# A change to a kernel

A Trainium2 kernel in raw Bass. Each change is traced through the code before it is run; then its result is given, and at the end why.

## The inputs

From the reference program:

~~~python
kernel_name = 'mk_dlrm_tower_d1_rec_r8_ce9ed8'
~~~

The reference program's inputs, by name, type and shape:

~~~text
dense_ctx: float32 [1024, 16]
ids: int32 [1024, 39]
tbl_0: float32 [1250, 16]
tbl_1: float32 [12500, 16]
tbl_2: float32 [12500, 16]
tbl_3: float32 [125000, 16]
tbl_4: float32 [1000, 16]
tbl_5: float32 [1000, 16]
tbl_6: float32 [12500, 16]
tbl_7: float32 [12500, 16]
tbl_8: float32 [125000, 16]
tbl_9: float32 [1000, 16]
tbl_10: float32 [1250, 16]
tbl_11: float32 [1000, 16]
tbl_12: float32 [1000, 16]
tbl_13: float32 [1250, 16]
tbl_14: float32 [125000, 16]
tbl_15: float32 [1250, 16]
tbl_16: float32 [125000, 16]
tbl_17: float32 [1000, 16]
tbl_18: float32 [1000, 16]
tbl_19: float32 [125000, 16]
tbl_20: float32 [12500, 16]
tbl_21: float32 [125000, 16]
tbl_22: float32 [12500, 16]
tbl_23: float32 [12500, 16]
tbl_24: float32 [1250, 16]
tbl_25: float32 [1250, 16]
tbl_26: float32 [12500, 16]
tbl_27: float32 [125000, 16]
tbl_28: float32 [1000, 16]
tbl_29: float32 [125000, 16]
tbl_30: float32 [1250, 16]
tbl_31: float32 [1250, 16]
tbl_32: float32 [125000, 16]
tbl_33: float32 [1250, 16]
tbl_34: float32 [1250, 16]
tbl_35: float32 [12500, 16]
tbl_36: float32 [125000, 16]
tbl_37: float32 [12500, 16]
tbl_38: float32 [12500, 16]
W_top1: float32 [400, 512]
b_top1: float32 [512]
W_top2: float32 [512, 256]
b_top2: float32 [256]
W_top3: float32 [256, 1]
L0_rec_W0: float32 [128, 1521]
L0_rec_b0: float32 [128]
L0_rec_W1: float32 [128, 4992]
L0_rec_b1: float32 [128]
L0_rec_W2: float32 [128, 4992]
L0_rec_b2: float32 [128]
~~~

## The kernel

This version passes the check below.

~~~python
from contextlib import ExitStack
import concourse.bass as bass
from concourse import mybir
P = 128
B, F, D, H = 1024, 39, 16, 128
TILES = B // P
GB = P // D
GPT = P // GB
SHIFTS = (F + 1) // 2
WRAP = F + SHIFTS - 1
SPK = P // F
KR = SPK * F
KT = -(-SHIFTS // SPK)
KLAST = (SHIFTS - (KT - 1) * SPK) * F
QG = 4
QUARTERS = GPT // QG
QC = QG * P
LAYOUTS = SHIFTS + SPK
NDENSE, N1, N2 = 16, 512, 256
FJ = F + 1
JC = 4
CHUNKS = -(-F // JC)
DVE_CHUNKS = [1, 3, 5, 7]
ACT_CHUNKS = [0, 2, 4, 6, 8, 9]
DC, AC = len(DVE_CHUNKS), len(ACT_CHUNKS)
ACT_BANKS = 3
SLOTS = 4
STEPS = DC * JC
POOL_STEPS = AC - 1
PARTS = 2 + JC
PAIR = 2
PPT = GPT // PAIR
ZLEAD, XLEAD = 4, 3
L0_PLACES = [(0, 3), (0, 4), (0, 6), (0, 8), (0, 9), (1, 0), (1, 1)]
X_ONE_PLACES = [(7, 1), (7, 8), (8, 5), (9, 1)]
X_F_PLACES = [(7, 1), (8, 0), (8, 4), (9, 1)]
EARLY = 21
GATHER_PLACES = [1, 3, 5]
XT = 6
F32 = mybir.dt.float32
F32R = mybir.dt.float32r
I32 = mybir.dt.int32
ALU = mybir.AluOpType
ACT = mybir.ActivationFunctionType
AX_X = mybir.AxisListType.X
def wait(eng, sem, t, per_tile, n):
    if isinstance(t, int) and t * per_tile + n <= 0:
        return
    eng.wait_ge(sem, t * per_tile + n)
def chunk_j(c):
    return range(JC * c, min(JC * c + JC, F))
def dlrm_cin_kernel(nc, tables, ids, dense_t, w0a, w0b, b0, w1_t, b1, w2_t, b2,
                    wt1, bt1, wt2, bt2, wt3, identity, row_mask, out):
    ctx = ExitStack()
    with ctx:
        def sb(name, shape, dt=F32):
            return ctx.enter_context(nc.sbuf_tensor(name, shape, dt))
        def pb(name):
            return ctx.enter_context(nc.psum_tensor(name, [P, 512], F32))
        def sem(name):
            return ctx.enter_context(nc.semaphore(name))
        w1_hi = sb("w1_hi", [P, F * H], F32R)
        w1_lo = sb("w1_lo", [P, F * H], F32R)
        w2 = sb("w2", [P, F, H])
        w0_hi = sb("w0_hi", [KR, KT, H], F32R)
        w0_lo = sb("w0_lo", [KR, KT, H], F32R)
        wt1_z = sb("wt1_z", [P, 3, N1])
        wt1_dense = sb("wt1_dense", [NDENSE, N1])
        wt2_sb = sb("wt2_sb", [P, N1 // P, N2])
        wt3_sb = sb("wt3_sb", [P, N2 // P])
        bt1_sb = sb("bt1_sb", [P, N1 // P])
        bt2_sb = sb("bt2_sb", [P, N2 // P])
        b0_sb = sb("b0_sb", [P, 1])
        b0_16 = sb("b0_16", [P, 1])
        b1_rows = sb("b1_rows", [P, H])
        b2_sb = sb("b2_sb", [P, 1])
        b2_16 = sb("b2_16", [P, 1])
        ident = sb("ident", [P, P])
        mask = sb("mask", [P, GB])
        dense = sb("dense", [NDENSE, B])
        ids_tile = sb("ids_tile", [P, F], I32)
        emb = sb("emb", [P, WRAP * D])
        x_f = sb("x_f", [P, P, D])
        x_bd = sb("x_bd", [P, GPT, F])
        x_now = sb("x_now", [P, 4, FJ])
        x_same = sb("x_same", [P, 2, QC])
        x_shift = sb("x_shift", [P, 2, KT, QC])
        z = sb("z", [P, KT, P])
        z_hi = sb("z_hi", [P, 2, KT, PAIR * P], F32R)
        z_lo = sb("z_lo", [P, 2, KT, PAIR * P], F32R)
        x1_hi = sb("x1_hi", [P, 4 * P], F32R)
        x1_lo = sb("x1_lo", [P, 4 * P], F32R)
        scaled = sb("scaled", [P, SLOTS, JC * H])
        w0_two = scaled[0:KR, :, :].rearrange("p s n -> p (s n)")[:, 0:2 * KT * H].rearrange(
            "p (a k h) -> p a k h", a=2, k=KT)
        parts = sb("parts", [P, 2, PARTS, H])
        x2 = sb("x2", [P, 2, H])
        x_diag = sb("x_diag", [P, 2, GB, FJ])
        g_sb = sb("g_sb", [P, FJ, P])
        w1_raw = g_sb[:, 0:F, :].rearrange("k j h -> k (j h)")
        res0 = sb("res0", [P, P])
        z_top = sb("z_top", [P, 3, P])
        h1 = sb("h1", [P, N1 // P, P])
        h2 = sb("h2", [P, N2 // P, P])
        y_sb = x_f[64:65, 0:P // D, :].rearrange("p b d -> p (b d)")
        y_act = [pb(f"y_act{n}") for n in range(ACT_BANKS)]
        y_dve = [pb("y_dve0"), pb("y_dve1")]
        cin0 = pb("cin0")[:, 0:PAIR * P]
        g_ps = pb("g_ps")
        misc = pb("misc")
        s_ids = sem("ids_loaded")
        s_gather = sem("gathered")
        s_w1 = sem("w1_loaded")
        s_w0 = sem("w0_loaded")
        s_w2 = sem("w2_loaded")
        s_const = sem("consts_loaded")
        s_top = sem("top_loaded")
        s_ones = sem("ones_set")
        s_w1hi = sem("w1_hi_made")
        s_w1lo = sem("w1_lo_made")
        s_w0sum = sem("w0_summed")
        s_w0hi = sem("w0_hi_made")
        s_w0lo = sem("w0_lo_made")
        s_zhi = sem("z_hi_made")
        s_zlo = sem("z_lo_made")
        s_bias = sem("biases_made")
        s_xt = sem("x_transposed")
        s_xf = sem("x_f_written")
        s_xbd = sem("x_bd_written")
        s_z = sem("z_made")
        s_now = sem("x_now_made")
        s_wrap = sem("emb_wrapped")
        s_lay = [sem("x_laid_out_even"), sem("x_laid_out_odd")]
        s_cin0 = sem("cin0_summed")
        s_x1hi = sem("x1_hi_made")
        s_x1lo = sem("x1_lo_made")
        s_res0 = sem("res0_made")
        s_yact = sem("y_for_act")
        s_ydve = sem("y_for_dve")
        s_scaled = sem("scaled")
        s_steps = sem("dve_steps")
        s_pool = sem("pool_steps")
        s_x2 = sem("x2_made")
        s_diag = sem("x_diag_made")
        s_g = sem("g_summed")
        s_gc = sem("g_written")
        s_cin2 = sem("cin2_summed")
        s_ztop0 = sem("z_top0_made")
        s_ztop1 = sem("z_top1_made")
        s_ztop2 = sem("z_top2_made")
        s_h1p = sem("h1_summed")
        s_h1 = sem("h1_made")
        s_h2p = sem("h2_summed")
        s_h2 = sem("h2_made")
        s_yp = sem("y_summed")
        s_y = sem("y_made")
        s_out = sem("y_stored")
        block = ctx.enter_context(nc.Block())
        def tiles(eng, body):
            body(0, True, False)
            with eng.Fori(1, TILES - 1) as t:
                body(t, False, False)
            body(TILES - 1, False, True)
        @block.sync
        def _(sp):
            def load_ids(t, row=None):
                wait(sp, s_gather, t, 16 * F, 0)
                sp.dma_start(ids_tile[:, :], ids[bass.ds(t * P if row is None else row, P), :]).then_inc(s_ids, 16)
            load_ids(0)
            sp.dma_start(ident[:, :], identity).then_inc(s_const, 16)
            sp.dma_start(mask[:, :], row_mask).then_inc(s_const, 16)
            sp.dma_start(b0_sb[:, :], b0).then_inc(s_const, 16)
            sp.dma_start(b2_sb[:, :], b2).then_inc(s_const, 16)
            sp.dma_start(b1_rows[:, :], bass.AP(b1.tensor, 0, [[0, P], [1, H]])).then_inc(s_const, 16)
            sp.dma_start(w0_two[:, 0], w0a).then_inc(s_w0, 16)
            sp.dma_start(w0_two[:, 1], w0b).then_inc(s_w0, 16)
            sp.dma_start(w1_raw, w1_t).then_inc(s_w1, 16)
            sp.dma_start(w2[:, :, :], w2_t).then_inc(s_w2, 16)
            sp.dma_start(wt1_z[:, :, :], wt1[0:3 * H, :].rearrange("(l p) n -> p l n", p=P)).then_inc(s_top, 16)
            sp.dma_start(wt1_dense[:, :], wt1[3 * H:3 * H + NDENSE, :]).then_inc(s_top, 16)
            sp.dma_start(wt2_sb[:, :, :], wt2.rearrange("(l p) n -> p l n", p=P)).then_inc(s_top, 16)
            sp.dma_start(wt3_sb[:, :], wt3).then_inc(s_top, 16)
            sp.dma_start(bt1_sb[:, :], bt1).then_inc(s_top, 16)
            sp.dma_start(bt2_sb[:, :], bt2).then_inc(s_top, 16)
            sp.dma_start(dense[:, :], dense_t).then_inc(s_top, 16)
            def lay_out(t, q):
                wait(sp, s_z, t, GPT, QG * (q - 1))
                if q == 0:
                    wait(sp, s_xf, t, 4, 4)
                cols = x_f[:, :, :].rearrange("f b d -> f (b d)")[:, q * QC:(q + 1) * QC]
                for k in range(SPK):
                    sp.dma_start(x_same[k * F:(k + 1) * F, q % 2, :], cols[0:F, :]).then_inc(s_lay[q % 2], 16)
                for s in range(SHIFTS):
                    row = s % SPK * F
                    sp.dma_start(x_shift[row:row + F, q % 2, s // SPK, :], cols[s:s + F, :]).then_inc(s_lay[q % 2], 16)
            def store(t, row=None):
                wait(sp, s_y, t, 1, 1)
                sp.dma_start(out[:, bass.ds(t * P if row is None else row, P)], y_sb).then_inc(s_out, 16)
            def body(t, first, last):
                ids_row = out_row = None
                if not first and not last:
                    ids_row, out_row = sp.snap((t + 2) * P), sp.snap((t - 1) * P)
                lay_out(t, 2)
                if not first:
                    store(t - 1, out_row)
                lay_out(t, 3)
                if not last:
                    load_ids(t + 2, ids_row)
                    lay_out(t + 1, 0)
                    lay_out(t + 1, 1)
            load_ids(1)
            sp.wait_ge(s_ones, 2)
            lay_out(0, 0)
            lay_out(0, 1)
            tiles(sp, body)
            store(TILES - 1)
            sp.wait_ge(s_out, 16 * TILES)
        @block.gpsimd
        def _(pool):
            def gather(t, fields):
                for f in fields:
                    nc.gpsimd.indirect_dma_start(
                        out=emb[:, f * D:(f + 1) * D], out_offset=None, in_=tables[f],
                        in_offset=bass.IndirectOffsetOnAxis(ap=ids_tile[:, f:f + 1], axis=0),
                    ).then_inc(s_gather, 16)
            def gather_waits(t):
                wait(pool, s_ids, t, 16, 16)
                wait(pool, s_xt, t, XT, -2)
            def add(t, n, out_, a, b):
                wait(pool, s_pool, t, GPT * POOL_STEPS, n)
                nc.gpsimd.tensor_tensor(out_, a, b, ALU.add).then_inc(s_pool, 1)
            def body(t, first, last):
                for i in range(GPT):
                    total = parts[:, i % 2, 2:PARTS, :].rearrange("p s h -> p (s h)")
                    if i == GPT - EARLY // 3 and not last:
                        gather_waits(t + 2)
                    wait(pool, s_x2, t, GPT, i - 1)
                    for m in range(1, AC):
                        wait(pool, s_scaled, t, GPT * AC, AC * i + m + 1)
                        n = len(chunk_j(ACT_CHUNKS[m])) * H
                        slot = (AC * i + m) % SLOTS
                        add(t, POOL_STEPS * i + m - 1, total[:, 0:n],
                            scaled[:, (slot - 1) % SLOTS, :] if m == 1 else total[:, 0:n], scaled[:, slot, 0:n])
                        if m in GATHER_PLACES and not last:
                            n = GATHER_PLACES.index(m)
                            if i < (F - EARLY) // 3:
                                gather(t + 1, [EARLY + 3 * i + n])
                            if i >= GPT - EARLY // 3:
                                gather(t + 2, [3 * (i - GPT + EARLY // 3) + n])
            gather_waits(0)
            gather(0, range(F))
            gather_waits(1)
            gather(1, range(EARLY))
            tiles(pool, body)
        @block.scalar
        def _(act):
            def x_f_copy(t, a):
                wait(act, s_xt, t, XT, a + 1)
                if a == 0:
                    for odd in range(2):
                        wait(act, s_lay[odd], t, 16 * LAYOUTS * QUARTERS // 2, 0)
                nc.scalar.copy(x_f[0:WRAP, :, 4 * a:4 * a + 4].rearrange("f b d -> f d b"),
                               misc[0:WRAP, 0:4 * P].rearrange("f (d b) -> f d b", d=4)).then_inc(s_xf, 1)
            def z_high(t, i):
                wait(act, s_cin0, t, PPT, i // PAIR - 1)
                wait(act, s_z, t, GPT, i + 1)
                c = i % PAIR * P
                nc.scalar.copy(z_hi[0:KR, i // PAIR % 2, :, c:c + P], z[0:KR, :, :]).then_inc(s_zhi, 1)
            def x1_high(t, pair):
                wait(act, s_yact, t, GPT * AC, PAIR * AC * (pair - 1))
                wait(act, s_cin0, t, PPT, pair + 1)
                c = pair % 2 * PAIR * P
                nc.scalar.activation(x1_hi[:, c:c + PAIR * P], cin0, ACT.Identity, bias=b0_sb[:, 0:1]).then_inc(s_x1hi, 1)
            def g_copy(t, i):
                wait(act, s_g, t, GPT, i + 1)
                if i == 0:
                    wait(act, s_cin2, t, 1, 0)
                    wait(act, s_ztop1, t, 1, 0)
                nc.scalar.copy(g_sb[:, :, GB * i:GB * i + GB].rearrange("k j b -> k b j"),
                               g_ps[:, 0:GB * FJ].rearrange("k (b j) -> k b j", b=GB)).then_inc(s_gc, 1)
            def scale(t, i, m):
                c = ACT_CHUNKS[m]
                slot = (AC * i + m) % SLOTS
                wait(act, s_yact, t, GPT * AC, AC * i + m + 1)
                q = AC * i + m - SLOTS
                n = POOL_STEPS * (q // AC) + max(q % AC - 1, 0) + 1
                wait(act, s_pool, t, GPT * POOL_STEPS, n)
                for k, j in enumerate(chunk_j(c)):
                    ins = nc.scalar.activation(scaled[:, slot, k * H:(k + 1) * H],
                                               y_act[(AC * i + m) % ACT_BANKS][:, k * H:(k + 1) * H], ACT.Copy,
                                               scale=x_now[:, i % 4, j:j + 1])
                ins.then_inc(s_scaled, 1)
            def res1_copy(t):
                wait(act, s_gc, t, GPT, GPT)
                wait(act, s_h1p, t, 1, 0)
                nc.scalar.copy(z_top[:, 1, :], g_sb[:, F, :]).then_inc(s_ztop1, 1)
            def res2_copy(t):
                wait(act, s_cin2, t, 1, 1)
                nc.scalar.activation(z_top[:, 2, :], misc[:, 0:P], ACT.Identity, bias=b2_16[:, 0:1]).then_inc(s_ztop2, 1)
            def relu1(t):
                wait(act, s_h1p, t, 1, 1)
                wait(act, s_h2p, t, 1, 0)
                for m in range(N1 // P):
                    ins = nc.scalar.activation(h1[:, m, :], misc[:, m * P:(m + 1) * P], ACT.Relu, bias=bt1_sb[:, m:m + 1])
                ins.then_inc(s_h1, 1)
            def relu2(t):
                wait(act, s_h2p, t, 1, 1)
                wait(act, s_yp, t, 1, 0)
                for m in range(N2 // P):
                    ins = nc.scalar.activation(h2[:, m, :], misc[:, m * P:(m + 1) * P], ACT.Relu, bias=bt2_sb[:, m:m + 1])
                ins.then_inc(s_h2, 1)
            def y_copy(t):
                wait(act, s_yp, t, 1, 1)
                wait(act, s_out, t, 16, 0)
                nc.scalar.copy(y_sb, misc[0:1, 0:P]).then_inc(s_y, 1)
            def body(t, first, last):
                for i in range(GPT):
                    wait(act, s_now, t, GPT, i + 1)
                    for m in range(AC):
                        scale(t, i, m)
                        if m == 0:
                            if i > 1:
                                g_copy(t, i - 2)
                            elif not first:
                                g_copy(t - 1, GPT - 2 + i)
                        if m == 1:
                            if i % PAIR == PAIR - 1 and not (last and i + 1 >= GPT):
                                x1_high(t, (i + 1) // PAIR)
                            if not (last and i + ZLEAD >= GPT):
                                z_high(t, i + ZLEAD)
                        if not last and (i, m) in X_F_PLACES:
                            x_f_copy(t + 1, X_F_PLACES.index((i, m)))
                    if not first:
                        if i == 1:
                            res1_copy(t - 1)
                            res2_copy(t - 1)
                        if i == 2:
                            relu1(t - 1)
                        if i == 3:
                            relu2(t - 1)
                        if i == 4:
                            y_copy(t - 1)
            act.wait_ge(s_w0sum, 1)
            nc.scalar.copy(w0_hi[:, :, :], w0_two[:, 0]).then_inc(s_w0hi, 1)
            act.wait_ge(s_w1, 16)
            nc.scalar.copy(w1_hi[:, :], w1_raw).then_inc(s_w1hi, 1)
            for a in range(4):
                x_f_copy(0, a)
            act.wait_ge(s_const, 80)
            for i in range(ZLEAD):
                z_high(0, i)
            x1_high(0, 0)
            act.wait_ge(s_top, 16 * 7)
            act.wait_ge(s_bias, 2)
            act.wait_ge(s_w1lo, 1)
            act.wait_ge(s_w0lo, 1)
            tiles(act, body)
            g_copy(TILES - 1, GPT - 2)
            g_copy(TILES - 1, GPT - 1)
            res1_copy(TILES - 1)
            res2_copy(TILES - 1)
            relu1(TILES - 1)
            relu2(TILES - 1)
            y_copy(TILES - 1)
        @block.vector
        def _(dve):
            def x_bd_copy(t, half):
                wait(dve, s_xt, t, XT, 5 + half)
                g0 = half * GPT // 2
                wait(dve, s_now, t, GPT, g0 - GPT // 2)
                src = misc[:, 0:GPT // 2 * F].rearrange("p (g f) -> p g f", f=F)
                nc.vector.tensor_copy(x_bd[:, g0:g0 + GPT // 2, :], src).then_inc(s_xbd, 1)
            def wrap(t):
                wait(dve, s_gather, t, 16 * F, 16 * F)
                wait(dve, s_xt, t, XT, -2)
                nc.vector.tensor_copy(emb[:, F * D:WRAP * D], emb[:, 0:(WRAP - F) * D]).then_inc(s_wrap, 1)
            def products(t, i):
                q = i // QG
                wait(dve, s_lay[q % 2], t, 16 * LAYOUTS * QUARTERS // 2, 16 * LAYOUTS * (q // 2 + 1))
                wait(dve, s_zhi, t, GPT, i)
                wait(dve, s_zlo, t, GPT, i)
                cols = slice(i % QG * P, (i % QG + 1) * P)
                nc.vector.tensor_tensor(z[0:KR, :, :], x_same[0:KR, q % 2, cols].unsqueeze(1).broadcast_to([KR, KT, P]),
                                        x_shift[0:KR, q % 2, :, cols], ALU.mult).then_inc(s_z, 1)
            def z_low(t, i):
                wait(dve, s_cin0, t, PPT, i // PAIR - 1)
                wait(dve, s_zhi, t, GPT, i + 1)
                pair, c = i // PAIR % 2, i % PAIR * P
                nc.vector.tensor_tensor(z_lo[0:KR, pair, :, c:c + P], z[0:KR, :, :],
                                        z_hi[0:KR, pair, :, c:c + P].bitcast(F32), ALU.subtract).then_inc(s_zlo, 1)
            def x_now_copy(t, i):
                g = i % GPT
                wait(dve, s_xbd, t, 2, 2 * (i // GPT) + (1 if g < GPT // 2 else 2))
                wait(dve, s_scaled, t, GPT * AC, AC * (i - 3))
                wait(dve, s_steps, t, GPT * STEPS, STEPS * (i - 3))
                wait(dve, s_diag, t, GPT, i - 3)
                nc.vector.tensor_copy(x_now[:, i % 4, 0:F], x_bd[:, g, 0:F]).then_inc(s_now, 1)
            def res0_sum(t, pair):
                if pair % PPT == 0:
                    wait(dve, s_ztop0, t, 1, pair // PPT)
                wait(dve, s_x1hi, t, PPT, pair + 1)
                b = pair % PPT * PAIR * GB
                nc.vector.tensor_reduce(res0[:, b:b + PAIR * GB], cin0.rearrange("h (b d) -> h b d", d=D),
                                        AX_X, ALU.add).then_inc(s_res0, 1)
            def x1_low(t, pair):
                wait(dve, s_x1hi, t, PPT, pair + 1)
                wait(dve, s_yact, t, GPT * AC, PAIR * AC * (pair - 1))
                c = pair % 2 * PAIR * P
                nc.vector.scalar_tensor_tensor(out=x1_lo[:, c:c + PAIR * P], in0=cin0, scalar=b0_sb[:, 0:1],
                                               in1=x1_hi[:, c:c + PAIR * P].bitcast(F32), op0=ALU.add,
                                               op1=ALU.subtract).then_inc(s_x1lo, 1)
            def multiply_add(t, i, m):
                wait(dve, s_ydve, t, GPT * DC, DC * i + m + 1)
                bank = y_dve[(DC * i + m) % 2]
                for k, j in enumerate(chunk_j(DVE_CHUNKS[m])):
                    n = JC * m + k
                    acc = parts[:, i % 2, n % 2, :]
                    y = bank[:, k * H:(k + 1) * H]
                    x = x_now[:, i % 4, j:j + 1]
                    wait(dve, s_steps, t, GPT * STEPS, STEPS * i + n - 1)
                    if n == 0:
                        wait(dve, s_x2, t, GPT, i - 1)
                    if n == 1:
                        ins = nc.vector.tensor_scalar(acc, y, x, None, ALU.mult)
                    else:
                        ins = nc.vector.scalar_tensor_tensor(out=acc, in0=y, scalar=x,
                                                             in1=b1_rows[:, :] if n == 0 else acc,
                                                             op0=ALU.mult, op1=ALU.add)
                    ins.then_inc(s_steps, 1)
            def x2_sum(t, i):
                wait(dve, s_pool, t, GPT * POOL_STEPS, POOL_STEPS * (i + 1))
                wait(dve, s_steps, t, GPT * STEPS, STEPS * (i + 1))
                wait(dve, s_g, t, GPT, i - 1)
                nc.vector.tensor_reduce(x2[:, i % 2, :], parts[:, i % 2, :, :].rearrange("p s h -> p h s"), AX_X,
                                        ALU.add).then_inc(s_x2, 1)
            def x_diagonal(t, i):
                wait(dve, s_g, t, GPT, i - 1)
                nc.vector.tensor_tensor(x_diag[:, i % 2, :, :], mask[:, :].unsqueeze(2).broadcast_to([P, GB, FJ]),
                                        x_now[:, i % 4, :].unsqueeze(1).broadcast_to([P, GB, FJ]),
                                        ALU.mult).then_inc(s_diag, 1)
            def body(t, first, last):
                for i in range(GPT):
                    wait(dve, s_now, t, GPT, i + 1)
                    multiply_add(t, i, 0)
                    if not (last and i + ZLEAD >= GPT):
                        products(t, i + ZLEAD)
                    multiply_add(t, i, 1)
                    if i % PAIR == PAIR - 1 and not (last and i + 1 >= GPT):
                        x1_low(t, (i + 1) // PAIR)
                    multiply_add(t, i, 2)
                    if i > 0:
                        x2_sum(t, i - 1)
                    elif not first:
                        x2_sum(t - 1, GPT - 1)
                    if i == GPT - 1:
                        wait(dve, s_res0, t, PPT, PPT)
                        wait(dve, s_h1p, t, 1, 0)
                        nc.vector.tensor_scalar(z_top[:, 0, :], res0[:, :], b0_16[:, 0:1], None,
                                                ALU.add).then_inc(s_ztop0, 1)
                    if i % PAIR == PAIR - 1 and not (last and i + 1 >= GPT):
                        res0_sum(t, (i + 1) // PAIR)
                    multiply_add(t, i, 3)
                    x_diagonal(t, i)
                    if not (last and i + ZLEAD >= GPT):
                        z_low(t, i + ZLEAD)
                    if not (last and i + XLEAD >= GPT):
                        x_now_copy(t, i + XLEAD)
                    if not last and i in (11, 13):
                        x_bd_copy(t + 1, int(i == 13))
                    if not last and i == 6:
                        wrap(t + 1)
            nc.vector.memset(x_now[:, :, F:FJ], 1.0).then_inc(s_ones, 1)
            nc.vector.memset(x_shift[:, :, KT - 1, :], 0.0).then_inc(s_ones, 1)
            dve.wait_ge(s_const, 80)
            nc.vector.tensor_scalar(b0_16[:, :], b0_sb[:, :], float(D), None, ALU.mult).then_inc(s_bias, 1)
            nc.vector.tensor_scalar(b2_16[:, :], b2_sb[:, :], float(D), None, ALU.mult).then_inc(s_bias, 1)
            dve.wait_ge(s_w0, 32)
            nc.vector.tensor_tensor(w0_two[:, 0], w0_two[:, 0], w0_two[:, 1], ALU.add).then_inc(s_w0sum, 1)
            dve.wait_ge(s_w0hi, 1)
            nc.vector.tensor_tensor(w0_lo[:, :, :], w0_two[:, 0], w0_hi[:, :, :].bitcast(F32),
                                    ALU.subtract).then_inc(s_w0lo, 1)
            dve.wait_ge(s_w1hi, 1)
            nc.vector.tensor_tensor(w1_lo[:, :], w1_raw, w1_hi[:, :].bitcast(F32),
                                    ALU.subtract).then_inc(s_w1lo, 1)
            wrap(0)
            x_bd_copy(0, 0)
            x_bd_copy(0, 1)
            for i in range(ZLEAD):
                products(0, i)
                z_low(0, i)
            for i in range(XLEAD):
                x_now_copy(0, i)
            res0_sum(0, 0)
            x1_low(0, 0)
            dve.wait_ge(s_bias, 2)
            dve.wait_ge(s_ones, 2)
            tiles(dve, body)
            x2_sum(TILES - 1, GPT - 1)
        @block.tensor
        def _(pe):
            def x_one_waits(t, a):
                if a == 0:
                    wait(pe, s_gather, t, 16 * F, 16 * F)
                    wait(pe, s_wrap, t, 1, 1)
                    wait(pe, s_y, t, 1, -1)
                    wait(pe, s_xbd, t, 2, 0)
                else:
                    wait(pe, s_xf, t, 4, a)
            def x_two_waits(t, half):
                wait(pe, s_xf, t, 4, 4)
                if half == 1:
                    wait(pe, s_xbd, t, 2, 1)
            def x_stage_one(t, a):
                for k in range(4):
                    d = 4 * a + k
                    ins = nc.tensor.transpose(misc[0:WRAP, k * P:(k + 1) * P],
                                              emb[:, :].rearrange("p (f d) -> p f d", d=D)[:, :, d], ident[:, :])
                ins.then_inc(s_xt, 1)
            def x_stage_two(t, half):
                for k in range(GPT // 2):
                    g = half * GPT // 2 + k
                    ins = nc.tensor.transpose(misc[:, k * F:(k + 1) * F], x_f[0:F, GB * g:GB * g + GB, :],
                                              ident[0:F, 0:F])
                ins.then_inc(s_xt, 1)
            def layer0(t, pair, k):
                if k == 0:
                    wait(pe, s_zlo, t, GPT, PAIR * pair + PAIR)
                    wait(pe, s_x1lo, t, PPT, pair)
                    wait(pe, s_res0, t, PPT, pair)
                rows = KR if k < KT - 1 else KLAST
                for n, (w, x) in enumerate(((w0_hi, z_hi), (w0_lo, z_hi), (w0_hi, z_lo))):
                    ins = nc.tensor.matmul(cin0, w[0:rows, k, :], x[0:rows, pair % 2, k, :],
                                           start=(k == 0 and n == 0), stop=(k == KT - 1 and n == 2))
                if k == KT - 1:
                    ins.then_inc(s_cin0, 1)
            def layer1_chunk(t, i, c):
                if c == 0:
                    wait(pe, s_x1lo, t, PPT, i // PAIR + 1)
                if c in ACT_CHUNKS:
                    n = AC * i + ACT_CHUNKS.index(c)
                    bank, ready = y_act[n % ACT_BANKS], s_yact
                    wait(pe, s_scaled, t, GPT * AC, n + 1 - ACT_BANKS)
                else:
                    n = DC * i + DVE_CHUNKS.index(c)
                    bank, ready = y_dve[n % 2], s_ydve
                    wait(pe, s_steps, t, GPT * STEPS, JC * (n - 1))
                lo, hi = JC * c * H, min(JC * c + JC, F) * H
                for p, (x, w) in enumerate(((x1_hi, w1_hi), (x1_hi, w1_lo), (x1_lo, w1_hi))):
                    ins = nc.tensor.matmul(bank[:, 0:hi - lo], x[:, i % 4 * P:(i % 4 + 1) * P], w[:, lo:hi], start=(p == 0), stop=(p == 2))
                ins.then_inc(ready, 1)
            def g_matmul(t, i):
                wait(pe, s_x2, t, GPT, i + 1)
                wait(pe, s_gc, t, GPT, i)
                nc.tensor.matmul(g_ps[:, 0:GB * FJ], x2[:, i % 2, :], x_diag[:, i % 2, :, :],
                                 start=True, stop=True).then_inc(s_g, 1)
            def layer2(t, js, last=False):
                for j in js:
                    if j == 0:
                        wait(pe, s_gc, t, GPT, GPT)
                        wait(pe, s_y, t, 1, 0)
                        wait(pe, s_xbd, t, 2, 2 if last else 4)
                    ins = nc.tensor.matmul(misc[:, 0:P], w2[:, j, :], g_sb[:, j, :], start=(j == 0), stop=(j == F - 1))
                    if j == F - 1:
                        ins.then_inc(s_cin2, 1)
            def top1(t, m):
                if m == 0:
                    wait(pe, s_ztop0, t, 1, 1)
                    wait(pe, s_ztop1, t, 1, 1)
                    wait(pe, s_ztop2, t, 1, 1)
                for k in range(3):
                    nc.tensor.matmul(misc[:, m * P:(m + 1) * P], wt1_z[:, k, m * P:(m + 1) * P], z_top[:, k, :],
                                     start=(k == 0), stop=False)
                ins = nc.tensor.matmul(misc[:, m * P:(m + 1) * P], wt1_dense[:, m * P:(m + 1) * P],
                                       dense[:, bass.ds(t * P, P)], start=False, stop=True)
                if m == N1 // P - 1:
                    ins.then_inc(s_h1p, 1)
            def top2(t, m):
                wait(pe, s_h1, t, 1, 1)
                for k in range(N1 // P):
                    ins = nc.tensor.matmul(misc[:, m * P:(m + 1) * P], wt2_sb[:, k, m * P:(m + 1) * P], h1[:, k, :],
                                           start=(k == 0), stop=(k == N1 // P - 1))
                if m == N2 // P - 1:
                    ins.then_inc(s_h2p, 1)
            def top3(t):
                wait(pe, s_h2, t, 1, 1)
                for k in range(N2 // P):
                    ins = nc.tensor.matmul(misc[0:1, 0:P], wt3_sb[:, k:k + 1], h2[:, k, :],
                                           start=(k == 0), stop=(k == N2 // P - 1))
                ins.then_inc(s_yp, 1)
            def body(t, first, last):
                for i in range(GPT):
                    for c in range(CHUNKS):
                        if not last and (i, c) in X_ONE_PLACES:
                            x_one_waits(t + 1, X_ONE_PLACES.index((i, c)))
                        if not last and i in (11, 13) and c == 6:
                            x_two_waits(t + 1, int(i == 13))
                        layer1_chunk(t, i, c)
                        if (i % PAIR, c) in L0_PLACES and not (last and i + PAIR >= GPT):
                            layer0(t, i // PAIR + 1, L0_PLACES.index((i % PAIR, c)))
                        if c == CHUNKS - 1:
                            if i > 0:
                                g_matmul(t, i - 1)
                            elif not first:
                                g_matmul(t - 1, GPT - 1)
                        if not first:
                            if i == 1 and c >= 2:
                                layer2(t - 1, range(5 * (c - 2), min(5 * (c - 2) + 5, F)))
                            if i == 2 and c in (4, 5, 6, 8):
                                top1(t - 1, (4, 5, 6, 8).index(c))
                            if i == 3 and c in (5, 6):
                                top2(t - 1, c - 5)
                            if i == 4 and c == 5:
                                top3(t - 1)
                        if not last:
                            if (i, c) in X_ONE_PLACES:
                                x_stage_one(t + 1, X_ONE_PLACES.index((i, c)))
                            if i in (11, 13) and c == 6:
                                x_stage_two(t + 1, int(i == 13))
            pe.wait_ge(s_const, 80)
            for a in range(4):
                x_one_waits(0, a)
                x_stage_one(0, a)
            for half in range(2):
                x_two_waits(0, half)
                x_stage_two(0, half)
            pe.wait_ge(s_w0lo, 1)
            for k in range(KT):
                layer0(0, 0, k)
            pe.wait_ge(s_w1lo, 1)
            pe.wait_ge(s_w2, 16)
            pe.wait_ge(s_top, 16 * 7)
            tiles(pe, body)
            g_matmul(TILES - 1, GPT - 1)
            layer2(TILES - 1, range(F), last=True)
            for m in range(N1 // P):
                top1(TILES - 1, m)
            for m in range(N2 // P):
                top2(TILES - 1, m)
            top3(TILES - 1)
def kernel(**inputs):
    import numpy as np
    import concourse.bacc as bacc
    from concourse.bass_utils import run_bass_kernel_spmd
    nc = bacc.Bacc("TRN2", target_bir_lowering=False, num_devices=1)
    a = {k: np.asarray(v) for k, v in inputs.items()}
    w0 = np.concatenate([a["L0_rec_W0"], np.zeros((H, 1), np.float32)], axis=1)
    zero = F * F
    i1 = np.tile(np.arange(F), SHIFTS)
    i2 = (i1 + np.repeat(np.arange(SHIFTS), F)) % F
    order_a, order_b = np.full(KT * KR, zero), np.full(KT * KR, zero)
    order_a[:len(i1)] = i1 * F + i2
    order_b[:len(i1)] = np.where(i1 == i2, zero, i2 * F + i1)
    def pair_rows(order):
        return np.ascontiguousarray(w0[:, order].T.reshape(KT, KR, H).transpose(1, 0, 2))
    def by_k(w):
        return w.reshape(H, F, H).transpose(2, 1, 0)
    arrays = {f"tbl_{f}": a[f"tbl_{f}"] for f in range(F)}
    arrays |= {
        "ids": np.concatenate([a["ids"], a["ids"][:P]]),
        "dense_t": a["dense_ctx"].T,
        "w0a": pair_rows(order_a), "w0b": pair_rows(order_b), "b0": a["L0_rec_b0"].reshape(H, 1),
        "w1_t": by_k(a["L0_rec_W1"]).reshape(H, F * H), "b1": a["L0_rec_b1"],
        "w2_t": by_k(a["L0_rec_W2"]), "b2": a["L0_rec_b2"].reshape(H, 1),
        "wt1": a["W_top1"], "bt1": a["b_top1"].reshape(N1 // P, P).T,
        "wt2": a["W_top2"], "bt2": a["b_top2"].reshape(N2 // P, P).T,
        "wt3": a["W_top3"].reshape(N2 // P, P).T,
        "identity": np.eye(P, dtype=np.float32),
        "row_mask": np.repeat(np.eye(GB, dtype=np.float32), D, axis=0),
    }
    arrays = {f"in_{k}": np.ascontiguousarray(v) for k, v in arrays.items()}
    args = [nc.dram_tensor(k, v.shape, mybir.dt.from_np(v.dtype), kind="ExternalInput").ap() for k, v in arrays.items()]
    out = nc.dram_tensor("out_y", (1, B), F32, kind="ExternalOutput").ap()
    dlrm_cin_kernel(nc, args[:F], *args[F:], out)
    r = run_bass_kernel_spmd(nc, [arrays], core_ids=[0])
    return r.results[0]["out_y"].reshape(B, 1)
~~~

## The check

Each version is built for the chip and then run in the instruction-level simulator with its race detector on. The run must end, and the outputs must be finite and agree with the reference within bounds. A version can fail by a data race, a semaphore race, a deadlock, NaN or inf, wrong values, a read of memory that it has not written, or a refusal by the build. The simulator fills memory that was never written with NaN and refuses most reads of bytes that still belong to an earlier tile.

## Change 1, to the kernel above

~~~diff
--- before.py
+++ after.py
@@ -50,7 +50,7 @@
 def chunk_j(c):
     return range(JC * c, min(JC * c + JC, F))
 def dlrm_cin_kernel(nc, tables, ids, dense_t, w0a, w0b, b0, w1_t, b1, w2_t, b2,
-                    wt1, bt1, wt2, bt2, wt3, identity, row_mask, out):
+                    wt1, bt1, wt2, bt2, wt3, identity, spreads, row_mask, out):
     ctx = ExitStack()
     with ctx:
         def sb(name, shape, dt=F32):
@@ -94,6 +94,8 @@
         w0_two = scaled[0:KR, :, :].rearrange("p s n -> p (s n)")[:, 0:2 * KT * H].rearrange(
             "p (a k h) -> p a k h", a=2, k=KT)
         parts = sb("parts", [P, 2, PARTS, H])
+        spread = parts[0:WRAP, :, :, :].rearrange("f a p h -> f (a p h)")[:, 0:(KT + 1) * KR].rearrange(
+            "f (n r) -> f n r", n=KT + 1)
         x2 = sb("x2", [P, 2, H])
         x_diag = sb("x_diag", [P, 2, GB, FJ])
         g_sb = sb("g_sb", [P, FJ, P])
@@ -105,9 +107,13 @@
         y_sb = x_f[64:65, 0:P // D, :].rearrange("p b d -> p (b d)")
         y_act = [pb(f"y_act{n}") for n in range(ACT_BANKS)]
         y_dve = [pb("y_dve0"), pb("y_dve1")]
-        cin0 = pb("cin0")[:, 0:PAIR * P]
+        cin0_bank = pb("cin0")
+        cin0 = cin0_bank[:, 0:PAIR * P]
         g_ps = pb("g_ps")
         misc = pb("misc")
+        one_banks = [misc, g_ps, y_act[0], y_act[1]]
+        two_banks = [y_act[2], y_dve[0]]
+        first_banks = [y_act[2], y_dve[0], y_dve[1], cin0_bank, *one_banks]
         s_ids = sem("ids_loaded")
         s_gather = sem("gathered")
         s_w1 = sem("w1_loaded")
@@ -130,6 +136,9 @@
         s_z = sem("z_made")
         s_now = sem("x_now_made")
         s_wrap = sem("emb_wrapped")
+        s_spread = sem("first_quarter_spread")
+        s_first_act = sem("first_quarter_written_by_act")
+        s_first_dve = sem("first_quarter_written_by_dve")
         s_lay = [sem("x_laid_out_even"), sem("x_laid_out_odd")]
         s_cin0 = sem("cin0_summed")
         s_x1hi = sem("x1_hi_made")
@@ -156,6 +165,16 @@
         s_y = sem("y_made")
         s_out = sem("y_stored")
         block = ctx.enter_context(nc.Block())
+        def first_copy(copy, m, written):
+            pair = m % (len(first_banks) // 2)
+            cols = slice(m // (len(first_banks) // 2) * PAIR * P, (m // (len(first_banks) // 2) + 1) * PAIR * P)
+            bank = first_banks[m][0:KR, :].rearrange("r (k n) -> r k n", k=2)
+            if pair == 0:
+                copy(x_same[0:KR, 0, cols], bank[:, 0, :])
+                ins = copy(x_shift[0:KR, 0, 0, cols], bank[:, 1, :])
+            else:
+                ins = copy(x_shift[0:KR, 0, 2 * pair - 1:2 * pair + 1, cols], bank)
+            ins.then_inc(written, 1)
         def tiles(eng, body):
             body(0, True, False)
             with eng.Fori(1, TILES - 1) as t:
@@ -172,6 +191,7 @@
             sp.dma_start(b0_sb[:, :], b0).then_inc(s_const, 16)
             sp.dma_start(b2_sb[:, :], b2).then_inc(s_const, 16)
             sp.dma_start(b1_rows[:, :], bass.AP(b1.tensor, 0, [[0, P], [1, H]])).then_inc(s_const, 16)
+            sp.dma_start(spread, spreads).then_inc(s_const, 16)
             sp.dma_start(w0_two[:, 0], w0a).then_inc(s_w0, 16)
             sp.dma_start(w0_two[:, 1], w0b).then_inc(s_w0, 16)
             sp.dma_start(w1_raw, w1_t).then_inc(s_w1, 16)
@@ -210,7 +230,7 @@
                     lay_out(t + 1, 1)
             load_ids(1)
             sp.wait_ge(s_ones, 2)
-            lay_out(0, 0)
+            sp.wait_ge(s_xf, 4)
             lay_out(0, 1)
             tiles(sp, body)
             store(TILES - 1)
@@ -254,13 +274,13 @@
             tiles(pool, body)
         @block.scalar
         def _(act):
-            def x_f_copy(t, a):
+            def x_f_copy(t, a, bank=misc):
                 wait(act, s_xt, t, XT, a + 1)
                 if a == 0:
                     for odd in range(2):
-                        wait(act, s_lay[odd], t, 16 * LAYOUTS * QUARTERS // 2, 0)
+                        wait(act, s_lay[odd], t, 16 * LAYOUTS * QUARTERS // 2, 16 * LAYOUTS * (odd - 1))
                 nc.scalar.copy(x_f[0:WRAP, :, 4 * a:4 * a + 4].rearrange("f b d -> f d b"),
-                               misc[0:WRAP, 0:4 * P].rearrange("f (d b) -> f d b", d=4)).then_inc(s_xf, 1)
+                               bank[0:WRAP, 0:4 * P].rearrange("f (d b) -> f d b", d=4)).then_inc(s_xf, 1)
             def z_high(t, i):
                 wait(act, s_cin0, t, PPT, i // PAIR - 1)
                 wait(act, s_z, t, GPT, i + 1)
@@ -345,11 +365,16 @@
             act.wait_ge(s_w1, 16)
             nc.scalar.copy(w1_hi[:, :], w1_raw).then_inc(s_w1hi, 1)
             for a in range(4):
-                x_f_copy(0, a)
-            act.wait_ge(s_const, 80)
-            for i in range(ZLEAD):
+                x_f_copy(0, a, one_banks[a])
+            act.wait_ge(s_const, 16 * 6)
+            for i in range(0, ZLEAD, PAIR):
+                for m in range(2 * i, 2 * i + 2 * PAIR, 2):
+                    act.wait_ge(s_spread, m + 1)
+                    first_copy(nc.scalar.copy, m, s_first_act)
                 z_high(0, i)
-            x1_high(0, 0)
+                if i == PAIR:
+                    x1_high(0, 0)
+                z_high(0, i + 1)
             act.wait_ge(s_top, 16 * 7)
             act.wait_ge(s_bias, 2)
             act.wait_ge(s_w1lo, 1)
@@ -364,11 +389,11 @@
             y_copy(TILES - 1)
         @block.vector
         def _(dve):
-            def x_bd_copy(t, half):
+            def x_bd_copy(t, half, bank=misc):
                 wait(dve, s_xt, t, XT, 5 + half)
                 g0 = half * GPT // 2
                 wait(dve, s_now, t, GPT, g0 - GPT // 2)
-                src = misc[:, 0:GPT // 2 * F].rearrange("p (g f) -> p g f", f=F)
+                src = bank[:, 0:GPT // 2 * F].rearrange("p (g f) -> p g f", f=F)
                 nc.vector.tensor_copy(x_bd[:, g0:g0 + GPT // 2, :], src).then_inc(s_xbd, 1)
             def wrap(t):
                 wait(dve, s_gather, t, 16 * F, 16 * F)
@@ -376,7 +401,7 @@
                 nc.vector.tensor_copy(emb[:, F * D:WRAP * D], emb[:, 0:(WRAP - F) * D]).then_inc(s_wrap, 1)
             def products(t, i):
                 q = i // QG
-                wait(dve, s_lay[q % 2], t, 16 * LAYOUTS * QUARTERS // 2, 16 * LAYOUTS * (q // 2 + 1))
+                wait(dve, s_lay[q % 2], t, 16 * LAYOUTS * QUARTERS // 2, 16 * LAYOUTS * (q // 2 + q % 2))
                 wait(dve, s_zhi, t, GPT, i)
                 wait(dve, s_zlo, t, GPT, i)
                 cols = slice(i % QG * P, (i % QG + 1) * P)
@@ -471,7 +496,7 @@
                         wrap(t + 1)
             nc.vector.memset(x_now[:, :, F:FJ], 1.0).then_inc(s_ones, 1)
             nc.vector.memset(x_shift[:, :, KT - 1, :], 0.0).then_inc(s_ones, 1)
-            dve.wait_ge(s_const, 80)
+            dve.wait_ge(s_const, 16 * 6)
             nc.vector.tensor_scalar(b0_16[:, :], b0_sb[:, :], float(D), None, ALU.mult).then_inc(s_bias, 1)
             nc.vector.tensor_scalar(b2_16[:, :], b2_sb[:, :], float(D), None, ALU.mult).then_inc(s_bias, 1)
             dve.wait_ge(s_w0, 32)
@@ -483,15 +508,24 @@
             nc.vector.tensor_tensor(w1_lo[:, :], w1_raw, w1_hi[:, :].bitcast(F32),
                                     ALU.subtract).then_inc(s_w1lo, 1)
             wrap(0)
-            x_bd_copy(0, 0)
-            x_bd_copy(0, 1)
-            for i in range(ZLEAD):
+            for i in range(0, ZLEAD, PAIR):
+                for m in range(2 * i + 1, 2 * i + 2 * PAIR, 2):
+                    dve.wait_ge(s_spread, m + 1)
+                    first_copy(nc.vector.tensor_copy, m, s_first_dve)
+                dve.wait_ge(s_first_act, i + PAIR)
+                dve.wait_ge(s_first_dve, i + PAIR)
                 products(0, i)
                 z_low(0, i)
-            for i in range(XLEAD):
-                x_now_copy(0, i)
-            res0_sum(0, 0)
-            x1_low(0, 0)
+                if i == PAIR:
+                    x1_low(0, 0)
+                    res0_sum(0, 0)
+                products(0, i + 1)
+                z_low(0, i + 1)
+                if i == 0:
+                    for half in range(2):
+                        x_bd_copy(0, half, two_banks[half])
+                    for n in range(XLEAD):
+                        x_now_copy(0, n)
             dve.wait_ge(s_bias, 2)
             dve.wait_ge(s_ones, 2)
             tiles(dve, body)
@@ -510,18 +544,25 @@
                 wait(pe, s_xf, t, 4, 4)
                 if half == 1:
                     wait(pe, s_xbd, t, 2, 1)
-            def x_stage_one(t, a):
+            def x_stage_one(t, a, bank=misc):
                 for k in range(4):
                     d = 4 * a + k
-                    ins = nc.tensor.transpose(misc[0:WRAP, k * P:(k + 1) * P],
+                    ins = nc.tensor.transpose(bank[0:WRAP, k * P:(k + 1) * P],
                                               emb[:, :].rearrange("p (f d) -> p f d", d=D)[:, :, d], ident[:, :])
                 ins.then_inc(s_xt, 1)
-            def x_stage_two(t, half):
+            def x_stage_two(t, half, bank=misc):
                 for k in range(GPT // 2):
                     g = half * GPT // 2 + k
-                    ins = nc.tensor.transpose(misc[:, k * F:(k + 1) * F], x_f[0:F, GB * g:GB * g + GB, :],
+                    ins = nc.tensor.transpose(bank[:, k * F:(k + 1) * F], x_f[0:F, GB * g:GB * g + GB, :],
                                               ident[0:F, 0:F])
                 ins.then_inc(s_xt, 1)
+            def first_fill(m):
+                pair, half = m % (len(first_banks) // 2), m // (len(first_banks) // 2)
+                b = slice(half * PAIR * GB, (half + 1) * PAIR * GB)
+                for k in range(2):
+                    ins = nc.tensor.matmul(first_banks[m][0:KR, k * PAIR * P:(k + 1) * PAIR * P],
+                                           spread[:, 2 * pair + k, :], x_f[0:WRAP, b, :], start=True, stop=True)
+                ins.then_inc(s_spread, 1)
             def layer0(t, pair, k):
                 if k == 0:
                     wait(pe, s_zlo, t, GPT, PAIR * pair + PAIR)
@@ -616,16 +657,24 @@
                                 x_stage_one(t + 1, X_ONE_PLACES.index((i, c)))
                             if i in (11, 13) and c == 6:
                                 x_stage_two(t + 1, int(i == 13))
-            pe.wait_ge(s_const, 80)
+            pe.wait_ge(s_const, 16 * 6)
+            x_one_waits(0, 0)
             for a in range(4):
-                x_one_waits(0, a)
-                x_stage_one(0, a)
+                x_stage_one(0, a, one_banks[a])
+            pe.wait_ge(s_xf, 4)
+            for m in range(len(first_banks)):
+                first_fill(m)
+            pe.wait_ge(s_first_act, 1)
+            pe.wait_ge(s_first_dve, 1)
             for half in range(2):
-                x_two_waits(0, half)
-                x_stage_two(0, half)
+                x_stage_two(0, half, two_banks[half])
             pe.wait_ge(s_w0lo, 1)
+            pe.wait_ge(s_first_dve, 2)
             for k in range(KT):
                 layer0(0, 0, k)
+            pe.wait_ge(s_first_act, len(first_banks) // 2)
+            pe.wait_ge(s_first_dve, len(first_banks) // 2)
+            pe.wait_ge(s_xbd, 2)
             pe.wait_ge(s_w1lo, 1)
             pe.wait_ge(s_w2, 16)
             pe.wait_ge(s_top, 16 * 7)
@@ -650,6 +699,11 @@
     order_a, order_b = np.full(KT * KR, zero), np.full(KT * KR, zero)
     order_a[:len(i1)] = i1 * F + i2
     order_b[:len(i1)] = np.where(i1 == i2, zero, i2 * F + i1)
+    spreads = np.zeros((WRAP, KT + 1, KR), np.float32)
+    spreads[i1[:KR], 0, np.arange(KR)] = 1
+    for shift in range(SHIFTS):
+        for i in range(F):
+            spreads[i + shift, 1 + shift // SPK, shift % SPK * F + i] = 1
     def pair_rows(order):
         return np.ascontiguousarray(w0[:, order].T.reshape(KT, KR, H).transpose(1, 0, 2))
     def by_k(w):
@@ -665,6 +719,7 @@
         "wt2": a["W_top2"], "bt2": a["b_top2"].reshape(N2 // P, P).T,
         "wt3": a["W_top3"].reshape(N2 // P, P).T,
         "identity": np.eye(P, dtype=np.float32),
+        "spreads": spreads,
         "row_mask": np.repeat(np.eye(GB, dtype=np.float32), D, axis=0),
     }
     arrays = {f"in_{k}": np.ascontiguousarray(v) for k, v in arrays.items()}
~~~

### Trace

1. The hunks, in diff order.
 - Signature: `spreads` is added between `identity` and `row_mask`.
 - `spread`: a view of `parts`, 58 partitions by 8*117 = 936 floats.
 - Banks: `cin0_bank` is named; `one_banks`, `two_banks` and `first_banks` list existing banks.
 - Semaphores: `s_spread`, `s_first_act`, `s_first_dve` are new.
 - `first_copy`: copies a bank into `x_same[.., 0, ..]` and `x_shift[.., 0, ..]`.
 - SP: a sixth constant DMA; `lay_out(0, 0)` gives way to `sp.wait_ge(s_xf, 4)`.
 - ACT: `x_f_copy` takes a bank, and its even `s_lay` count drops by one layout; the prologue interleaves copies, `z_high` and `x1_high`.
 - DVE: `x_bd_copy` takes a bank; the `products` count changes; the prologue is reordered.
 - PE: stages one and two take banks, `first_fill` is new, and the prologue waits change.
 - Host: `spreads` is built and added to `arrays`.

2. Shapes and operands. F=39, SHIFTS=20, WRAP=58, SPK=3, KR=117, KT=7. `parts` holds 2*6*128 = 1536 floats per partition, so 936 fit. `first_fill` has stationary `spread[:, n, :]` [58,117], moving `x_f[0:58, 16 b, 16 d]` (256 columns) and output [117,256] at column 0 or 256 of a 512-float bank. All start at partition 0, both inputs are fp32 in SBUF, and the output is PSUM. ACT and DVE may read PSUM and write SBUF. The dict order identity, spreads, row_mask matches the signature. No SBUF is added and the banks remain eight.

3. Does the second `start=True` matmul damage the first half of its bank? The Trainium skill's PSUM page says such a start clears written bits over the bank, not data. Neither half accumulates later, so both results stand.

4. Values. `pair = m % 4` and `half = m // 4`. Pair 0 uses spreads 0 and 1, giving `x_same` and shift plane 0. Pairs 1, 2, 3 use spreads 2/3, 4/5, 6/7 and write planes 1:3, 3:5, 5:7. Plane n of `spreads` beyond 0 is shift//3 = n-1, row `shift % 3 * 39 + i`, source row i+shift (at most 57). That equals `x_shift[row:row + F, .., s // SPK, :] <- cols[s:s + F]`. Rows 78 to 116 of plane 6 get zero times finite data, which is zero, as the memset leaves them. `x_f[0:58]` is complete after four copies, so no NaN enters the sum. Half 0 covers columns 0..255 (groups 0, 1), half 1 256..511 (groups 2, 3).

5. Constants. Six DMAs give 96, and all three waits are `16 * 6`. The sixth is the only writer of `spread`, and PE passes 96 before `first_fill`. Can `parts` be overwritten while PE reads `spread`? `multiply_add` first waits `s_ydve`, raised by a later PE matmul; Pool waits `s_scaled`, whose ACT producer waits `s_yact`, also later on PE. Matmuls complete in program order by the TensorE page, so this closes.

6. Stage one. PE waits the gathers (624) and `s_wrap`, then writes `misc`, `g_ps`, `y_act[0]`, `y_act[1]`. The dropped `s_xf` waits protected one shared `misc`; four separate banks do not need them. ACT reads bank a after `s_xt >= a + 1`. PE then waits `s_xf >= 4`, so fills m=4..7 overwrite these four banks only after their reads.

7. Fills and copies. `s_spread` reaches m+1 after bank m. ACT takes m=0, 2, 4, 6 and DVE 1, 3, 5, 7, each waiting `m + 1`, so the two readers and PE are never in one bank together. PE waits `s_first_act >= 1` and `s_first_dve >= 1` before stage two: `y_act[2]` is m=0 and `y_dve[0]` is m=1, both drained. `layer0` writes `cin0_bank`, m=3, the second DVE copy: `s_first_dve >= 2` closes it.

8. Before the loop PE waits 4 and 4, plus `s_xbd >= 2`. `y_dve[1]` (m=2), `misc` (m=4), `g_ps` (m=5), `y_act[0]` (m=6) and `y_act[1]` (m=7) are drained; `y_act[2]` and `y_dve[0]` are released by `s_xbd`. `cin0` is released for pair 1 by `s_x1lo >= 1` and `s_res0 >= 1`. No bank is left uncovered.

9. Does the prologue complete? DVE: copies 1, 3; waits ACT's 2 and its own 2; products 0 (`s_z`=1). ACT, after copies 0, 2, does `z_high` 0; DVE `z_low` 0; products 1; ACT `z_high` 1; `z_low` 1. DVE then needs `s_xt` 5 and 6, which PE gives after first copies only. `x_now_copy` 0..2 needs `s_xbd >= 1`. PE's `layer0(0, 0)` needs `s_zlo >= 2`, already met.
 Second trip: ACT copies 4, 6, DVE 5, 7; products 2; `z_high` 2; `z_low` 2. ACT's `x1_high` waits `s_cin0 >= 1`, which PE supplies without needing group 2. DVE `x1_low` and `res0_sum` follow `s_x1hi`; then products 3, `z_high` 3, `z_low` 3. No cycle.

10. Same-engine hazards on DVE. Products read `x_shift` planes DVE itself wrote: `dve.wait_ge(s_first_dve, i + PAIR)` covers it (2, then 4). The memset of plane 6 precedes the copies 3 and 7: `wrap` follows it on DVE, PE waits `s_wrap`, and DVE waits `s_spread`, so the order is carried back. `z` reuse still waits `s_zhi` and `s_zlo` at i.

11. Layout counts. One layout is 16*23 = 368, one tile 736 per parity. Tile 0 now issues one even layout. Products q=0 of tile t wait 736t: earlier tiles give 736t-368, plus the new one, 736t. For q=2, 736t+368; odd q=1 and q=3 need 368 and 736 more, and the formula `q // 2 + q % 2` yields 0, 1, 1, 2. `x_f_copy(1, 0)` waits even 368 and odd 736: all tile 0 layouts. A mid tile t=4 waits even 2944-368 = 2576, again exactly all before it. Could another layout meet the same wait early? `lay_out(1, 0)` waits `s_xf >= 8`, after that copy; `lay_out(0, 3)` waits `s_z >= 8`, after products 4 passed the odd 368. Closed.

12. `lay_out(0, 2)` overwrites slot 0 after `s_z >= 4`; products 0..3 have read it and DVE had waited both engines' copies, so ACT's writes are ordered too. `lay_out(0, 1)` keeps `s_ones >= 2` and gets `s_xf >= 4` directly. PE's reads of `x_f` precede the `s_xt >= 7` that `x_f_copy(1, 0)` waits for.

13. Weighing: every new bank reuse, count and alias closes. The riskiest access is stage two writing `y_act[2]` and `y_dve[0]` just after the fills; `pe.wait_ge(s_first_act, 1)` and `pe.wait_ge(s_first_dve, 1)` close it. The forecast is that the run ends with right values.

Verdict before the run: it passes the check (chance of passing: 91 in 100).

### Result

The version passed the check.

## Why change 1 passed

A near version read memory that it had not written, or went out of bounds:

~~~text
RuntimeError: Attempt to read data for sbuf tensor x_f (id: 27) accessed memory that's uninitialized
~~~

From that version to this one:

~~~diff
--- before.py
+++ after.py
@@ -231,4 +231,5 @@
             load_ids(1)
             sp.wait_ge(s_ones, 2)
+            sp.wait_ge(s_xf, 4)
             lay_out(0, 1)
             tiles(sp, body)
~~~

The place where the near version breaks is the first x_f layout by DMA. In the kernel before the change, `lay_out(0, 0)` ran just before `lay_out(0, 1)` on SP, and its branch `if q == 0:` held `wait(sp, s_xf, t, 4, 4)`. That wait also protected `lay_out(0, 1)` behind it. The change removes the call and the wait goes with it.

`lay_out(0, 1)` has no wait of its own here. `wait(sp, s_z, t, GPT, QG * (q - 1))` comes to 0 for t=0, q=1, so the helper returns at `if isinstance(t, int) and t * per_tile + n <= 0:`. `s_ones` counts only two DVE memsets, neither of which writes `x_f`. The inserted `sp.wait_ge(s_xf, 4)` keeps SP until all four ACT copies have filled `x_f`.

The near version differs only by lacking that line, and its message names `x_f` as uninitialized. The message names no reader; the layout DMAs of `lay_out(0, 1)` are the likely one, since PE still has `pe.wait_ge(s_xf, 4)` before `first_fill`. The rule is from the code: SP must wait until the producer's writes are complete, here through `s_xf`, before its DMA reads them.

The trace in hindsight. Step 12 decided it: "`lay_out(0, 1)` keeps `s_ones >= 2` and gets `s_xf >= 4` directly." Recounted: 16*23 = 368 per layout, 736 per parity and tile, 2576 for even layouts at t=4, and `s_xt >= 7` for the next tile's first copy.

Step 12 gave this wait half a sentence and did not show that the `s_z` wait inside `lay_out(0, 1)` comes to 0. Step 13 ranked the bank reuse by stage two as riskiest, while the near version broke at the SP wait.

Step 10 relies on DVE queue order from the memset to `wrap` without citing a rule. The pass shows the simulator raised no objection there; it settles nothing about the chip.

To carry over. When a change drops the first of several calls on a queue, list the waits inside it and check whether a later call on that queue relied on them, evaluating that later call's own wait counts at the first tile.
